# A change to a kernel

A Trainium2 kernel in raw Bass. Each change is traced through the code before it is run; then its result is given, and at the end why.

## The inputs

From the reference program:

~~~python
kernel_name = 'mk_conv_preact_d4_conv_nchw16_r4_758e38'
~~~

The reference program's inputs, by name, type and shape:

~~~text
x: float32 [8, 16, 128, 128]
L0_conv_weights: float32 [16, 16, 3, 3]
L0_conv_biases: float32 [16]
L2_conv_weight: float32 [16, 16, 3, 3]
L3_conv_K: float32 [3, 3, 16, 16]
~~~

## The kernel

This version passes the check below. Parts that the changes do not touch are left out, as marked.

~~~python
import copy
import concourse.bass as bass
import numpy as np
from concourse import mybir
from contextlib import ExitStack
B, C, H, W = 8, 16, 128, 128
G = 8
GC = C // G
EPS = 1e-5
TAPS = 3
WIN = 8
OUT_ROWS = WIN - TAPS + 1
NBLK = -(-H // OUT_ROWS)
LAST_ROW = H + 1 - WIN
OP = OUT_ROWS * C
FULL = (NBLK - 1) * OUT_ROWS
SPLIT_G = [(0, 4), (4, 4), (8, 4), (12, 4), (16, 4), (20, 2)]
NG = len(SPLIT_G)
WN = TAPS * OP
NMAT = 4
ROUNDS = C // (2 * NMAT)
NCHK = C // NMAT
STEPS = 5
K_IDENT = 0
K_SEL = K_IDENT + 128
K_RES = K_SEL + 128
K_TAP = K_RES + WN
K_HOT = K_TAP + TAPS * OUT_ROWS
K_EDGE = K_HOT + G
K_SHARE = K_EDGE + 4
K_ALL = K_SHARE + 4
def window_row(k):
    return OUT_ROWS * k - 1 if k < NBLK - 1 else LAST_ROW
# ... lines 34 to 52 left out
    for dy in range(TAPS):
# ... lines 54 to 62 left out
def at(per, b, n=0):
    return b * per + n
def wait(eng, sem, value):
    if isinstance(value, int) and value <= 0:
        return
    eng.wait_ge(sem, value)
def build(nc, x, w0, b0, w2, w3, consts, y, rows_dram):
    f32, f32r = mybir.dt.float32, mybir.dt.float32r
    ALU, ACT, AX = mybir.AluOpType, mybir.ActivationFunctionType, mybir.AxisListType
    ctx = ExitStack()
    with ctx:
        def sb(name, shape, dt=f32):
            return ctx.enter_context(nc.sbuf_tensor(name, shape, dt))
        def pb(name, shape):
            return ctx.enter_context(nc.psum_tensor(name, shape, f32))
        def sem(name):
            return ctx.enter_context(nc.semaphore(name))
# ... lines 80 to 84 left out
        tap_mask = cst[:, K_TAP:K_TAP + TAPS * OUT_ROWS].rearrange("p (d r) -> p d r", d=TAPS)
# ... lines 86 to 97 left out
        s_toep = sem("s_toep")
# ... lines 99 to 125 left out
        cA, cC = Conv("A", w0), Conv("C", w2)
        cD = Conv("D", w3, cA.d)
        cA1 = copy.copy(cA)
        cA1.win, cA1.d, cA1.out, cA1.w, cA1.scaled = cC.win, cC.d, cC.out, cC.w, cC.scaled
        cA1.col = sb("col_A1", [128, 16])
        cA1.mv = sb("mv_A1", [128, 2, 2])
        cA1.bn = sb("bn_A1", [128, NBLK // 3 + 1, 6])
        s_pad = sem("pad_C_ready")
        bias = sb("bias", [OP, 1])
        x1 = sb("x1", [H, C, W])
        x2 = sb("x2", [H, C, W])
        DN = sb("DN", [H, C, W])
# ... lines 138 to 142 left out
        R = [[sb(f"R{s}{j}", [128, NMAT, 128]) for j in range(2)] for s in range(2)]
        V = [sb(f"V{ch}", [128, NMAT, 128]) for ch in range(NCHK)]
        U = [sb(f"U{ch}", [128, NMAT, 128]) for ch in range(NCHK)]
# ... lines 146 to 157 left out
        s_x1 = sem("x1_rows_loaded")
        s_x1_pool = sem("x1_rows_0_loaded_by_pool")
        sB_bn, sB_sum, sB_ve, sB_sd, sB_ready = (sem(f"rows_B_{n}") for n in ("stat", "sum", "var", "sqrt", "ready"))
# ... lines 161 to 183 left out
        s_y = sem("y_stored")
        s_yrow = sem("y_last_row_stored")
        s_y_pool = sem("y_stored_by_pool")
        s_tail = [sem(f"last_win_D{p}_loaded") for p in range(3)]
        block = ctx.enter_context(nc.Block())
        SP_X, POOL_X = (0, 1, 2, 5), (3, 4)
        n_xs_sp = sum(SPLIT_G[g][1] for g in SP_X)
        n_x = NBLK - n_xs_sp
        n_x1 = NBLK
        POOL_ROWS = (1, 4)
        n_x1_pool = sum(SPLIT_G[g][1] for g in POOL_ROWS)
        def x1_moved(b):
            return at(16 * n_x1, b, -16 * n_x1_pool)
        n_xs = NCHK + 2
        n_x2 = NG + 1
        n_x3 = 5
        n_y = NBLK
        def load_x(eng, b, g):
            second = isinstance(b, int) and b == 1
            win = (cA1 if second else cA).win
            by_sp, by_pool = (s_xsp1, s_xpool1) if second else (s_xsp, cA.s_win)
            if second:
                eng.wait_ge(s_zero, 2)
            else:
                wait(eng, cA.s_dl, at(NG, b - 1, g + 1))
            k0, kn = SPLIT_G[g]
            for k in range(k0, k0 + kn):
                h0 = window_row(k)
                lo, hi = max(h0, 0), min(h0 + WIN, H)
                eng.dma_start(win[(lo - h0) * C:(hi - h0) * C, k, :],
                              x[bass.ds(b, 1), :, lo:hi, :].rearrange("b c h w -> (b h) c w"))\
                    .then_inc(by_sp if g in SP_X else by_pool, 16)
        def rows_from_windows(eng, b, g, done=s_x1):
            if g == 0:
                wait(eng, s_keep, at(1, b))
                wait(eng, s_U, at(NCHK, b - 1, 2))
            eng.wait_ge(cA.s_out, at(NG, b, g + 1))
            k0, kn = SPLIT_G[g]
            out = (cA1 if isinstance(b, int) and b == 1 else cA).out
            for k in range(k0, k0 + kn):
                if k < NBLK - 1:
                    eng.dma_start(x1[OUT_ROWS * k:OUT_ROWS * (k + 1), :, :], out[:, k, :])\
                        .then_inc(done, 16)
                else:
                    first = FULL - (LAST_ROW + 1)
                    eng.dma_start(x1[FULL:H, :, :], out[first * C:OP, k, :]).then_inc(s_x1, 16)
        def store_x2(sp, b, ch):
            if ch == 0:
                wait(sp, cC.s_win, at(16 * n_x2, b))
            sp.wait_ge(s_x2, at(NCHK, b, ch + 1))
            cs = slice(NMAT * ch, NMAT * (ch + 1))
            sp.dma_start(rows_dram[1:H + 1, cs, :], x2[:, cs, :]).then_inc(s_xs, 16)
        def store_x2_edges(sp, b):
            sp.wait_ge(s_x2, at(NCHK, b, NCHK))
            sp.dma_start(rows_dram[0:1, :, :], x2[H - 1:H, :, :]).then_inc(s_xs, 16)
            sp.dma_start(rows_dram[H + 1:H + 2, :, :], x2[0:1, :, :]).then_inc(s_xs, 16)
        def load_x2(sp, b, g):
            if g == 0:
                wait(sp, cC.s_dl, at(NG, b))
                if isinstance(b, int) and b == 0:
                    sp.wait_ge(cA.s_dl, 2 * NG)
                sp.wait_ge(s_xs, at(16 * n_xs, b, 16 * n_xs))
            k0, kn = SPLIT_G[g]
            regular = min(kn, NBLK - 1 - k0)
            def windows(first_row, n):
                return bass.AP(tensor=rows_dram.tensor, offset=rows_dram.offset + first_row * C * W,
                               ap=[[W, WIN * C], [OUT_ROWS * C * W, n], [1, W]])
            sp.dma_start(cC.win[:, k0:k0 + regular, :], windows(OUT_ROWS * k0, regular)).then_inc(cC.s_win, 16)
            if regular < kn:
                sp.dma_start(cC.win[:, NBLK - 1:NBLK, :], windows(LAST_ROW + 1, 1)).then_inc(cC.s_win, 16)
        def windows_from_windows(sp, b):
            sp.wait_ge(cC.s_out, at(NG, b, NG))
            wait(sp, cD.s_dl, at(NG, b))
            o, w, last = cC.out, cD.win, NBLK - 1
            above = window_row(last) - OUT_ROWS * (last - 1)
            below = OUT_ROWS * last - (LAST_ROW + 1)
            sp.dma_start(w[C:C + OP, :, :], o[:, :, :]).then_inc(cD.s_win, 16)
            sp.dma_start(w[0:C, 1:last, :], o[OP - C:OP, 0:last - 1, :]).then_inc(cD.s_win, 16)
            sp.dma_start(w[0:C, last, :], o[above * C:(above + 1) * C, last - 1, :]).then_inc(cD.s_win, 16)
            sp.dma_start(w[(WIN - 1) * C:, 0:last - 1, :], o[0:C, 1:last, :]).then_inc(cD.s_win, 16)
            sp.dma_start(w[(WIN - 1) * C:, last - 1, :], o[below * C:(below + 1) * C, last, :])\
                .then_inc(cD.s_win, 16)
        TAIL = [(0, 9, 3), (9, 18, 5), (18, NBLK, NG)]
        def windows_from_windows_last(sp):
            o, w, last = cC.out, cD.win, NBLK - 1
            wait(sp, cD.s_dl, at(NG, B - 1))
            for (k0, k1, groups), s in zip(TAIL, s_tail):
                sp.wait_ge(cC.s_out, at(NG, B - 1, groups))
                sp.dma_start(w[C:C + OP, k0:k1, :], o[:, k0:k1, :]).then_inc(s, 16)
                a0, a1 = max(k0, 1), min(k1, last)
                sp.dma_start(w[0:C, a0:a1, :], o[OP - C:OP, a0 - 1:a1 - 1, :]).then_inc(s, 16)
                b1 = min(k1, last - 1)
                sp.dma_start(w[(WIN - 1) * C:, k0:b1, :], o[0:C, k0 + 1:b1 + 1, :]).then_inc(s, 16)
            above = window_row(last) - OUT_ROWS * (last - 1)
            below = OUT_ROWS * last - (LAST_ROW + 1)
            sp.dma_start(w[0:C, last, :], o[above * C:(above + 1) * C, last - 1, :]).then_inc(s_tail[-1], 16)
            sp.dma_start(w[(WIN - 1) * C:, last - 1, :], o[below * C:(below + 1) * C, last, :])\
                .then_inc(s_tail[-1], 16)
        def store_y(sp, b, groups=range(NG), done=None):
            done = done or s_y
            def rows(lo, hi):
                return y[bass.ds(b, 1), :, lo:hi, :].rearrange("b c h w -> (b h) c w")
            wait(sp, s_ycol, at(1, b, 1))
            if 0 in groups:
                sp.dma_start(rows(H - 1, H), cC.out[OP - C:OP, NBLK - 1, :]).then_inc(s_yrow, 16)
            for g in groups:
                k0, kn = SPLIT_G[g]
                wait(sp, cD.s_out, at(NG, b, g + 1))
                for k in reversed(range(k0, k0 + kn)):
                    if k < NBLK - 1:
                        sp.dma_start(rows(OUT_ROWS * k, OUT_ROWS * (k + 1)), cD.out[:, k, :]).then_inc(done, 16)
                    else:
                        first = FULL - (LAST_ROW + 1)
                        sp.dma_start(rows(FULL, H - 1), cD.out[first * C:OP - C, k, :]).then_inc(done, 16)
        def newton(dve, link, inv, ve, sd, t1, t2):
            link(dve.reciprocal(t1, sd))
            link(dve.tensor_tensor(t2, t1, t1, ALU.mult))
            link(dve.tensor_tensor(t2, t2, ve, ALU.mult))
            link(dve.tensor_scalar(t2, t2, -0.5, 1.5, ALU.mult, ALU.add))
            link(dve.tensor_tensor(inv, t1, t2, ALU.mult))
        class Chain:
            def __init__(self, eng, s, per, b, done=0):
                self.eng, self.s, self.per, self.b, self.n = eng, s, per, b, done
            def __call__(self, ins):
                self.n += 1
                ins.then_inc(self.s, 1)
                self.eng.wait_ge(self.s, at(self.per, self.b, self.n))
        MEAN, NEG, VE, SD, T1, T2, INV, OUTB, DEV, ADD, SPARE, PART, SUM = 0, 1, 2, 3, 4, 5, 6, 7, 8, 10, 12, 13, 14
        def col(c, j, n=1, rows=128):
            return c.col[0:rows, j:j + n]
        NWIN_1, NWIN_2, NWIN_3 = 3, 8, 5
        NWIN = NWIN_1 + NWIN_2 + NWIN_3 + 2
        def is_tail(c, b):
            return c is cD and isinstance(b, int) and b == B - 1
        def shares(dve, link, c, b, main, last):
            rows, j = (OP, 2) if is_tail(c, b) else (128, 0)
            link(dve.tensor_tensor(col(c, PART, rows=rows), last, share[0:rows, j + 1:j + 2], ALU.mult))
            dve.scalar_tensor_tensor(col(c, SUM, rows=rows), main, share[0:rows, j:j + 1],
                                     col(c, PART, rows=rows), ALU.mult, ALU.add).then_inc(c.s_stat, 1)
        def win_stats_1(dve, c, b, *parts):
            n, last = (n_x3 if c is cD else n_x), NBLK // 3
            tail = is_tail(c, b)
            rows, src = (OP, cC.out) if tail else (128, c.win)
            for part in parts:
                turn = b if c is cD or (isinstance(b, int) and b == 0) else b - 1
                if c is cA1 and part < 2:
                    dve.wait_ge(*((s_xsp1, 16 * n_xs_sp), (s_xpool1, 16 * n))[part])
                elif c is cA and part == 0:
                    dve.wait_ge(s_xsp, at(16 * n_xs_sp, turn, 16 * n_xs_sp))
                elif not tail and c is not cA1 and part == (1 if c is cA else 0):
                    dve.wait_ge(c.s_win, at(16 * n, turn, 16 * n))
                for j in (range(3), range(3, 6), range(6, last))[part]:
                    if tail:
                        dve.wait_ge(cC.s_out, at(NG, b, (3 * j + 2) // SPLIT_G[0][1] + 1))
                    dve.bn_stats(c.bn[0:rows, j, :], src[:, 3 * j:3 * j + 3, :])
                if part == 2:
                    link = Chain(dve, c.s_chain, NWIN, b)
                    link(dve.bn_stats(c.bn[0:rows, last, :], src[:, NBLK - 1, :]))
                    dve.memset(col(c, SPARE), 0.0)
                    dve.bn_aggr(c.mv[0:rows, 0, :], c.bn[0:rows, 0:last, :])
                    link(dve.bn_aggr(c.mv[0:rows, 1, :], c.bn[0:rows, last, :]))
                    shares(dve, link, c, b, c.mv[0:rows, 0, 0:1], c.mv[0:rows, 1, 0:1])
                    assert link.n == NWIN_1
        def win_stats_2(dve, c, b):
            link = Chain(dve, c.s_chain, NWIN, b, NWIN_1)
            rows = OP if is_tail(c, b) else 128
            dve.wait_ge(c.s_sum, at(2, b, 1))
            link(dve.tensor_copy(col(c, MEAN), win_ps[:, 0:1]))
            dev2 = col(c, DEV, 2, rows=rows)
            link(dve.tensor_scalar(dev2, c.mv[0:rows, :, 0], col(c, MEAN, rows=rows), None, ALU.subtract))
            link(dve.tensor_tensor(dev2, dev2, dev2, ALU.mult))
            link(dve.tensor_tensor(dev2, dev2, c.mv[0:rows, :, 1], ALU.add))
            shares(dve, link, c, b, col(c, DEV, rows=rows), col(c, DEV + 1, rows=rows))
            if is_tail(c, b):
                dve.wait_ge(s_tail[0], 16 * 3)
                dve.wait_ge(s_tail[2], 16 * 5)
            link(dve.tensor_scalar(col(c, ADD, 2), edge_drop, col(c, MEAN), None, ALU.mult))
            link(dve.tensor_scalar(col(c, NEG), col(c, MEAN), -1.0, None, ALU.mult))
            dve.tensor_scalar(c.win[:, 0, :], c.win[:, 0, :], edge_keep[:, 0:1], col(c, ADD),
                              ALU.mult, ALU.add)
            if c is not cD:
                link(dve.tensor_tensor(col(c, OUTB, rows=OP), col(c, MEAN, rows=OP), bias[:, :], ALU.add))
            else:
                link(dve.tensor_copy(col(c, OUTB), col(c, MEAN)))
            dve.tensor_scalar(c.win[:, NBLK - 1, :], c.win[:, NBLK - 1, :], edge_keep[:, 1:2],
                              col(c, ADD + 1), ALU.mult, ALU.add).then_inc(c.s_fix, 1)
            assert link.n == NWIN_1 + NWIN_2
        def win_stats_3(dve, c, b):
            link = Chain(dve, c.s_chain, NWIN, b, NWIN_1 + NWIN_2)
            dve.wait_ge(c.s_sum, at(2, b, 2))
            dve.tensor_scalar(col(c, VE), win_ps[:, 1:2], EPS, None, ALU.add).then_inc(c.s_ve, 1)
            dve.wait_ge(c.s_sd, at(1, b, 1))
            newton(dve, link, col(c, INV), col(c, VE), col(c, SD), col(c, T1), col(c, T2))
        def win_weights(dve, c, b):
            conv_weights(dve, Chain(dve, c.s_chain, NWIN, b, NWIN - 2), c, b, col(c, INV))
        def conv_weights(dve, link, c, b, inv):
            if c is not cA1:
                wait(dve, c.s_acc, at(NG, b))
            if c is cC and isinstance(b, int) and b == 0:
                dve.wait_ge(cA.s_acc, 2 * NG)
            link(dve.scalar_tensor_tensor(c.scaled[:, :], c.base[:, :], inv, residual, ALU.mult, ALU.add))
            link(dve.tensor_copy(c.w[:, 0, :], c.scaled[:, :]))
            dve.tensor_tensor(c.w[:, 1, :], c.scaled[:, :], c.w[:, 0, :].bitcast(f32), ALU.subtract)\
                .then_inc(c.s_w, 1)
        def low_parts(dve, c, b, g):
            k0, kn = SPLIT_G[g]
            dve.wait_ge(c.s_dh, at(NG, b, g + 1))
            dve.scalar_tensor_tensor(c.d[:, 1, k0:k0 + kn, 1:W + 1], c.win[:, k0:k0 + kn, :], col(c, MEAN),
                                     c.d[:, 0, k0:k0 + kn, 1:W + 1].bitcast(f32),
                                     ALU.subtract, ALU.subtract).then_inc(c.s_dl, 1)
        def high_parts(act, c, b, g):
            k0, kn = SPLIT_G[g]
            if c is cD:
                if isinstance(b, int) and b + 2 >= B:
                    act.wait_ge(cA.s_acc, at(NG, B))
                else:
                    act.wait_ge(cA.s_acc, at(NG, b + 2, g + 1))
            if is_tail(c, b) and g == 0:
                act.wait_ge(s_tail[1], 16 * 3)
            if g == 0:
                act.wait_ge(c.s_fix, at(1, b, 1))
                if c is not cA1:
                    wait(act, c.s_acc, at(NG, b))
                if c is cC and isinstance(b, int) and b == 0:
                    act.wait_ge(cA.s_acc, 2 * NG)
                if c is cA:
                    wait(act, cD.s_acc, at(NG, b - 2))
                if c is cC:
                    act.wait_ge(c.s_win, at(16 * n_x2, b, 16 * n_x2))
            act.activation(c.d[:, 0, k0:k0 + kn, 1:W + 1], c.win[:, k0:k0 + kn, :], ACT.Identity,
                           bias=col(c, NEG)).then_inc(c.s_dh, 1)
        def win_mean(pe, c, b):
            rows = OP if is_tail(c, b) else 128
            pe.wait_ge(c.s_stat, at(2, b, 1))
            pe.matmul(win_ps[:, 0:1], same_group[0:rows, :], col(c, SUM, rows=rows), start=True, stop=True)\
                .then_inc(c.s_sum, 1)
        def win_var(pe, c, b):
            rows = OP if is_tail(c, b) else 128
            pe.wait_ge(c.s_stat, at(2, b, 2))
            pe.matmul(win_ps[:, 1:2], same_group[0:rows, :], col(c, SUM, rows=rows), start=True, stop=True)\
                .then_inc(c.s_sum, 1)
        NROW = 4 + 5
        def row_stats_1(dve, rows, s_bn, half):
            for g in range(half * G // 2, (half + 1) * G // 2):
                ins = dve.bn_stats(st[:, g, :], rows[:, GC * g:GC * (g + 1), :])
            if half == 1:
                ins.then_inc(s_bn, 1)
        def row_stats_2(dve, link, s_bn, s_sum, t, b):
            mean = t[:, 0, :]
            halves = st[:, :, :].rearrange("p g (a t) -> p (g a) t", t=3)
            dve.wait_ge(s_bn, at(2, b, 1))
            dve.wait_ge(s_sum, at(2, b, 1))
            link(dve.tensor_reduce(mean, row_ps[:, 0:2 * G].rearrange("p (g a) -> p g a", a=2), AX.X, ALU.add))
            d, sq = dev[:, 0, :], dev[:, 1, :]
            link(dve.tensor_tensor(d.rearrange("p (g a) -> p g a", a=2),
                                   halves[:, :, 1].rearrange("p (g a) -> p g a", a=2),
                                   mean.unsqueeze(2).broadcast_to([128, G, 2]), ALU.subtract))
            link(dve.scalar_tensor_tensor(sq, d, float(GC * W // 2), d, ALU.mult, ALU.mult))
            dve.tensor_tensor(sq, sq, halves[:, :, 2], ALU.add).then_inc(s_bn, 1)
        def row_stats_3(dve, link, s_sum, s_ve, t, b):
            dve.wait_ge(s_sum, at(2, b, 2))
            link(dve.tensor_reduce(t[:, 4, :], row_ps[:, 2 * G:4 * G].rearrange("p (g a) -> p g a", a=2),
                                   AX.X, ALU.add))
            dve.tensor_scalar(t[:, 2, :], t[:, 4, :], EPS, None, ALU.add).then_inc(s_ve, 1)
        def row_stats_4(dve, link, s_sd, t, b):
            dve.wait_ge(s_sd, at(1, b, 1))
            newton(dve, link, t[:, 1, :], t[:, 2, :], t[:, 3, :], t[:, 4, :], t[:, 5, :])
        def row_mean(pe, s_bn, s_sum, b):
            pe.wait_ge(s_bn, at(2, b, 1))
            pe.matmul(row_ps[:, 0:2 * G], ones_mean[:, :],
                      st[:, :, :].rearrange("p g (a t) -> p (g a) t", t=3)[:, :, 1],
                      start=True, stop=True).then_inc(s_sum, 1)
        def row_var(pe, s_bn, s_sum, b):
            pe.wait_ge(s_bn, at(2, b, 2))
            pe.matmul(row_ps[:, 2 * G:4 * G], ones_var[:, :], dev[:, 1, :], start=True, stop=True)\
                .then_inc(s_sum, 1)
        def conv_group(pe, c, b, g, prev, beside=False):
            k0, kn = SPLIT_G[g]
            if g == 0:
                pe.wait_ge(c.s_w, at(1, b, 1))
            pe.wait_ge(c.s_dl, at(NG, b, g + 1))
            if c is cC:
                pe.wait_ge(s_pad, at(NG, b, g + 1))
            if beside and g < 2:
                pe.wait_ge(s_V0, at(NCHK, b + 1, 2 + g + 1))
            elif g >= 2:
                pe.wait_ge(c.s_out, at(NG, b, g - 1))
            elif prev is not None:
                pe.wait_ge(prev[0].s_out, at(NG, prev[1], NG - 1 + g))
            n = 0
            for dx in range(TAPS):
                for wp, dp in ((0, 0), (0, 1), (1, 0)):
                    ins = pe.matmul(conv_ps[g % 2][0:OP, 0:kn, :], c.w[:, wp, dx * OP:(dx + 1) * OP],
                                    c.d[:, dp, k0:k0 + kn, dx:dx + W], start=n == 0, stop=n == 8)
                    n += 1
            ins.then_inc(c.s_acc, 1)
        def conv_out(act, c, b, g):
            k0, kn = SPLIT_G[g]
            act.wait_ge(c.s_acc, at(NG, b, g + 1))
            if g == 0:
                if c is cA:
                    wait(act, s_x1, x1_moved(b) if not isinstance(b, int) or b else 0)
                if c is cC and isinstance(b, int) and b == 0:
                    act.wait_ge(s_x1, x1_moved(2))
                if c is cC:
                    wait(act, cD.s_win, at(16 * n_x3, b))
                    wait(act, s_ycol, at(1, b))
                    wait(act, s_yrow, at(16, b))
                if c is cD:
                    wait(act, s_y, at(16 * n_y, b))
            wn = W - 1 if c is cD else W
            act.activation(c.out[:, k0:k0 + kn, 0:wn], conv_ps[g % 2][0:OP, 0:kn, 0:wn], ACT.Identity,
                           bias=col(c, OUTB, rows=OP)).then_inc(c.s_out, 1)
        def copy_column(pool, out, in_):
            p, *n = out.shape
            ones = ones_all[0:p, 0:int(np.prod(n))]
            if len(n) == 3:
                ones = ones.rearrange("p (a k o) -> p a k o", a=n[0], o=1)
            else:
                ones = ones.unsqueeze(2)
            return pool.tensor_tensor(out, in_, ones, ALU.mult)
        def y_column(pool, i):
            pool.wait_ge(cC.s_out, at(NG, i, NG))
            wait(pool, s_y, at(16 * n_y, i))
            copy_column(pool, cD.out[:, :, W - 1:W], cC.out[:, :, W - 1:W]).then_inc(s_ycol, 1)
        per_R = NCHK * (STEPS - 1)
        per_V = NCHK * (STEPS - 1)
        per_Vp = NCHK * STEPS
        T_ps = [V_ps[0], V_ps[1], conv_ps[0], conv_ps[1]]
        def n_R(r, k, s):
            return 2 * (STEPS - 1) * r + 2 * k + s + 1
        def n_Vp(r, k, s):
            return 2 * STEPS * r + 2 * k + s + 1
        def sp_cycle(sp, i, prev, nxt, nxt2):
            if prev:
                windows_from_windows(sp, i - 1)
            if nxt2:
                for g in SP_X:
                    load_x(sp, i + 2, g)
            store_x2(sp, i, 0)
            store_x2(sp, i, 1)
            if nxt:
                for g in range(NG):
                    rows_from_windows(sp, i + 1, g)
            store_x2(sp, i, 2)
            store_x2(sp, i, 3)
            store_x2_edges(sp, i)
            for g in range(NG):
                load_x2(sp, i, g)
            if prev:
                store_y(sp, i - 1)
        def pe_gram(pe, b, ch):
            s = ch % 2
            if ch >= 2:
                pe.wait_ge(s_R, at(per_R, b, n_R(0, STEPS - 2, s)))
            for m in range(NMAT):
                ins = pe.matmul(R_ps[s][:, m, :], DN[:, NMAT * ch + m, :], DN[:, NMAT * ch + m, :],
                                start=True, stop=True)
            ins.then_inc(s_Gr, 1)
        def pe_norms(pe, b, prev, nxt):
            wait(pe, s_x2, at(NCHK, b))
            for ch in range(NCHK):
# ... lines 546 to 548 left out
                if ch >= 2:
                    if isinstance(b, int) and b < 2:
                        pe.wait_ge(cA.s_out, at(NG, 1, NG + ch - 3))
                    else:
                        pe.wait_ge(cD.s_out, at(NG, b - 2, NG + ch - 3))
                for m in range(NMAT):
# ... lines 555 to 570 left out
        def pe_step(pe, b, r, k):
            for s in range(2):
# ... lines 573 to 591 left out
                ins.then_inc(s_Vp, 1)
        def pe_cycle(pe, i, prev, nxt, nxt2):
            pe_norms(pe, i, prev, nxt)
            if nxt and prev:
# ... lines 596 to 622 left out
        def pe_end(pe):
            i = B - 1
            for g in range(NG):
                conv_group(pe, cC, i, g, (cD, i - 1))
            win_mean(pe, cD, i)
            win_var(pe, cD, i)
            for g in range(NG):
                conv_group(pe, cD, i, g, (cC, i))
        def act_sqrt(act, s_ve, s_sd, out, in_, b):
            act.wait_ge(s_ve, at(1, b, 1))
            act.activation(out, in_, ACT.Sqrt).then_inc(s_sd, 1)
# ... lines 634 to 645 left out
        def act_step(act, b, r, k, s):
            act.wait_ge(s_Rp, at(per_R, b, n_R(r, k, s)))
            if k > 0:
                act.wait_ge(s_Vp, at(per_Vp, b, n_Vp(r, k - 1, s)))
            act.activation(R[s][(k + 1 + r) % 2][:, :, :], R_ps[s][:, :, :], ACT.Copy).then_inc(s_R, 1)
        def win_sqrt(act, c, b):
            act_sqrt(act, c.s_ve, c.s_sd, col(c, SD), col(c, VE), b)
        def keep_x1(act, b):
            wait(act, s_xs, at(16 * n_xs, b))
            c1 = NMAT * NCHK // 2
            act.activation(x2[:, c1:C, :], x1[:, c1:C, :], ACT.Copy).then_inc(s_keep, 1)
        def act_cycle(act, i, prev, nxt, nxt2):
            act_norms(act, i, prev, nxt)
            for k in range(STEPS - 1):
# ... lines 660 to 692 left out
        def act_end(act):
            i = B - 1
            for g in range(2, NG):
                high_parts(act, cC, i, g)
            for g in range(NG):
                conv_out(act, cC, i, g)
            win_sqrt(act, cD, i)
            for g in range(NG):
                high_parts(act, cD, i, g)
            for g in range(NG):
                conv_out(act, cD, i, g)
        NROW_B = NROW + 1
        perB = NROW_B + 5
        perRC = NROW + 7
        def dve_norms(dve, b, prev, nxt):
# ... lines 708 to 734 left out
            link(dve.tensor_tensor(scl[:, 2, :].rearrange("p (g a) -> p g a", a=GC),
                                   scl[:, 1, :].rearrange("p (g a) -> p g a", a=GC),
                                   tB[:, 4, :].unsqueeze(2).broadcast_to([128, G, GC]), ALU.mult))
            dve.tensor_scalar(scl[:, 3, :], scl[:, 2, :], -1.0, None, ALU.mult).then_inc(s_sc, 1)
            dve_R0(dve, b, 1)
        def dve_R0(dve, b, ch):
# ... lines 741 to 749 left out
        def dve_step(dve, b, r, k, s):
            ch = 2 * r + s
            dve.wait_ge(s_Vp, at(per_Vp, b, n_Vp(r, k, s)))
            if k == 0:
                dve.wait_ge(s_V0s, at(NCHK, b, ch + 1))
                if ch == 0:
                    dve.wait_ge(s_sc, at(1, b, 1))
                for m in range(NMAT):
                    ins = dve.scalar_tensor_tensor(V[ch][:, m, :], V_ps[s][:, m, :],
                                                   scl[:, 3, NMAT * ch + m:NMAT * ch + m + 1],
                                                   U[ch][:, m, :], ALU.mult, ALU.add)
                ins.then_inc(s_V, 1)
            elif k < STEPS - 1:
                dve.wait_ge(s_V, at(per_V, b, n_R(r, k - 1, s)))
                dve.tensor_tensor(V[ch][:, :, :], V_ps[s][:, :, :], V[ch][:, :, :], ALU.add).then_inc(s_V, 1)
            else:
                dve.wait_ge(s_U, at(NCHK, b, ch + 1))
                if ch == 0:
                    wait(dve, s_xs, at(16 * n_xs, b))
                dve.tensor_tensor(x2[:, NMAT * ch:NMAT * (ch + 1), :], V_ps[s][:, :, :],
                                  U[ch][:, :, :], ALU.add).then_inc(s_x2, 1)
        def dve_rows_C_mean(dve, link, b):
            row_stats_2(dve, link, sC_bn, sC_sum, tC, b)
            link(dve.tensor_tensor(pick[:, 0, :], tC[:, 0, :], onehot, ALU.mult))
            link(dve.tensor_reduce(col(cC, MEAN), pick[:, 0, :], AX.X, ALU.add))
            dve.tensor_scalar(col(cC, NEG), col(cC, MEAN), -1.0, None, ALU.mult).then_inc(cC.s_fix, 1)
            link(dve.tensor_copy(col(cC, OUTB), col(cC, MEAN)))
        def dve_rows_C_weights(dve, link, b):
            row_stats_4(dve, link, sC_sd, tC, b)
            link(dve.tensor_tensor(pick[:, 1, :], tC[:, 1, :], onehot, ALU.mult))
            link(dve.tensor_reduce(col(cC, INV), pick[:, 1, :], AX.X, ALU.add))
            conv_weights(dve, link, cC, b, col(cC, INV))
            assert link.n == perRC, link.n
        def dve_rows_B_end(dve, link, b):
            row_stats_4(dve, link, sB_sd, tB, b)
            link(dve.tensor_tensor(tB[:, 4, :], tB[:, 2, :], tB[:, 1, :], ALU.mult))
            assert link.n == NROW_B, link.n
        def dve_cycle(dve, i, prev, nxt, nxt2):
            dve_norms(dve, i, prev, nxt)
            if nxt and prev:
                low_parts(dve, cA, i + 1, 0)
                low_parts(dve, cA, i + 1, 1)
            for k in range(STEPS):
                for s in range(2):
                    dve_step(dve, i, 0, k, s)
                    if nxt and (k, s) == (0, 1) and prev:
                        win_stats_3(dve, cA, i + 1)
                    if nxt and (k, s) == (1, 0) and prev:
                        win_weights(dve, cA, i + 1)
                    if nxt and prev and (1, 1) <= (k, s) <= (3, 0):
                        low_parts(dve, cA, i + 1, 2 * k + s - 1)
                    if prev and (k, s) == (3, 1):
                        win_stats_1(dve, cD, i - 1, 0)
            if prev and nxt:
                win_stats_1(dve, cD, i - 1, 1, 2)
            dve_R0(dve, i, 2)
            dve_R0(dve, i, 3)
            if prev and nxt:
                win_stats_2(dve, cD, i - 1)
            if nxt2:
                win_stats_1(dve, cA, i + 2, 0)
            if prev and nxt:
                win_stats_3(dve, cD, i - 1)
                win_weights(dve, cD, i - 1)
            if not nxt:
                win_stats_1(dve, cD, i - 1, 1, 2)
            for k in range(STEPS):
                for s in range(2):
                    dve_step(dve, i, 1, k, s)
                    if nxt2 and (k, s) in ((0, 1), (1, 0)):
                        win_stats_1(dve, cA, i + 2, 1 + k)
                    if prev and nxt and (k, s) == (1, 1):
                        dve.wait_ge(s_x1, x1_moved(i + 2))
                        row_stats_1(dve, x1, sB_bn, 0)
                    if prev and nxt and (k, s) == (2, 0):
                        row_stats_1(dve, x1, sB_bn, 1)
                    if not nxt and (k, s) == (1, 0):
                        win_stats_2(dve, cD, i - 1)
                    if not nxt and (k, s) == (2, 1):
                        win_stats_3(dve, cD, i - 1)
                    if not nxt and (k, s) == (3, 0):
                        win_weights(dve, cD, i - 1)
                    if prev and (k, s) == (2, 1):
                        low_parts(dve, cD, i - 1, 0)
                    if prev and nxt and (k, s) == (3, 1):
                        link_B = Chain(dve, s_chainB, perB, i + 1)
                        row_stats_2(dve, link_B, sB_bn, sB_sum, tB, i + 1)
                    if prev and (k, s) == (3, 1):
                        low_parts(dve, cD, i - 1, 1)
                    if prev and (k, s) == (4, 0):
                        low_parts(dve, cD, i - 1, 2)
            if not prev:
                dve.wait_ge(s_x1, x1_moved(i + 2))
                row_stats_1(dve, x1, sB_bn, 0)
                row_stats_1(dve, x1, sB_bn, 1)
                link_B = Chain(dve, s_chainB, perB, i + 1)
                row_stats_2(dve, link_B, sB_bn, sB_sum, tB, i + 1)
                dve.wait_ge(sB_bn, at(2, i + 1, 2))
            dve.wait_ge(s_x2, at(NCHK, i, NCHK))
            row_stats_1(dve, x2, sC_bn, 0)
            if nxt:
                row_stats_3(dve, link_B, sB_sum, sB_ve, tB, i + 1)
            row_stats_1(dve, x2, sC_bn, 1)
            if prev:
                low_parts(dve, cD, i - 1, 3)
                low_parts(dve, cD, i - 1, 4)
            link = Chain(dve, s_chainC, perRC, i)
            dve_rows_C_mean(dve, link, i)
            if prev:
                low_parts(dve, cD, i - 1, 5)
            row_stats_3(dve, link, sC_sum, sC_ve, tC, i)
            if nxt:
                dve_rows_B_end(dve, link_B, i + 1)
            dve_rows_C_weights(dve, link, i)
            low_parts(dve, cC, i, 0)
            low_parts(dve, cC, i, 1)
        def dve_end(dve):
            for g in range(2, NG):
                low_parts(dve, cC, B - 1, g)
            win_stats_1(dve, cD, B - 1, 0, 1, 2)
            win_stats_2(dve, cD, B - 1)
# ... lines 871 to 874 left out
        def pool_DN(pool, b):
            pool.wait_ge(sB_bn, at(2, b, 2))
            wait(pool, s_Gr, at(NCHK, b))
            for ch in range(NCHK):
                gs = slice(ch * NMAT // GC, (ch + 1) * NMAT // GC)
                pool.tensor_tensor(
                    DN[:, NMAT * ch:NMAT * (ch + 1), :].rearrange("p (g a) w -> p g (a w)", a=GC),
                    x1[:, NMAT * ch:NMAT * (ch + 1), :].rearrange("p (g a) w -> p g (a w)", a=GC),
                    tB[:, 0, gs].unsqueeze(2).broadcast_to([128, NMAT // GC, GC * W]),
                    ALU.subtract).then_inc(s_DN, 1)
        def pool_pads(pool, b, *groups):
            for g in groups:
                k0, kn = SPLIT_G[g]
                pool.wait_ge(cC.s_dl, at(NG, b, g + 1))
                d = cC.d[:, :, k0:k0 + kn, :]
                copy_column(pool, d[:, :, :, 0:1], d[:, :, :, W:W + 1].bitcast(f32))
                copy_column(pool, d[:, :, :, W + 1:W + 2], d[:, :, :, 1:2].bitcast(f32)).then_inc(s_pad, 1)
        def pool_add(pool, b, ch):
            pool.wait_ge(s_V, at(per_V, b, n_R(ch // 2, STEPS - 2, ch % 2)))
            if ch == 2:
                pool.wait_ge(s_keep, at(1, b, 1))
            kept = x1 if ch < 2 else x2
            pool.tensor_tensor(U[ch][:, :, :], V[ch][:, :, :], kept[:, NMAT * ch:NMAT * (ch + 1), :],
                               ALU.add).then_inc(s_U, 1)
        def pool_cycle(pool, i, prev, nxt, nxt2):
            if prev:
                pool_pads(pool, i - 1, 2, 3, 4, 5)
            for ch in range(NCHK):
                pool.wait_ge(s_sc, at(1, i, 1))
                pool.tensor_tensor(U[ch][:, :, :], V[ch][:, :, :],
                                   scl[:, 2, NMAT * ch:NMAT * (ch + 1)].unsqueeze(2)
                                   .broadcast_to([128, NMAT, 128]), ALU.mult).then_inc(s_V0s, 1)
            if prev:
                y_column(pool, i - 1)
            pool_add(pool, i, 0)
            pool_add(pool, i, 1)
            if nxt2:
                for g in POOL_X:
                    load_x(pool, i + 2, g)
            pool_add(pool, i, 2)
            pool_add(pool, i, 3)
            if nxt:
                pool_DN(pool, i + 1)
            pool_pads(pool, i, 0, 1)
        def cycles(eng, cycle):
            cycle(eng, 0, False, True, True)
            cycle(eng, 1, True, True, True)
            with eng.Fori(2, B - 2) as i:
                cycle(eng, i, True, True, True)
            cycle(eng, B - 2, True, True, False)
            cycle(eng, B - 1, True, False, False)
        def load_taps(sp, c):
            sp.dma_start(c.compact[:, :, :, :].rearrange("p y x c -> p (y x c)"),
                         bass.AP(tensor=c.weights.tensor, offset=c.weights.offset,
                                 ap=[[0, WIN], [TAPS * TAPS * C, C], [1, TAPS * TAPS * C]]))\
                .then_inc(s_wld if c is cA else s_wrest, 16)
        @block.sync
        def _(sp):
            sp.dma_start(cst[:, :], consts).then_inc(s_cst, 16)
            load_taps(sp, cA)
            sp.wait_ge(s_zero, 1)
            for g in SP_X:
                load_x(sp, 0, g)
            load_taps(sp, cC)
            load_taps(sp, cD)
            sp.dma_start(bias[:, :], bass.AP(tensor=b0.tensor, offset=b0.offset,
                                             ap=[[0, OUT_ROWS], [1, C], [1, 1]])).then_inc(s_wrest, 16)
            for g in SP_X:
                load_x(sp, 1, g)
            for g in (0, 2, 3, 5):
                rows_from_windows(sp, 0, g)
            cycles(sp, sp_cycle)
            windows_from_windows_last(sp)
            store_y(sp, B - 1, (0, 2, 4, 5))
            sp.wait_ge(s_y, 16 * (n_y * B - SPLIT_G[1][1] - SPLIT_G[3][1]))
            sp.wait_ge(s_yrow, 16 * B)
        @block.gpsimd
        def _(pool):
            pool.wait_ge(s_zero, 1)
            for g in POOL_X:
                load_x(pool, 0, g)
            pool.memset(ones_mean[:, :], 1.0 / (GC * W)).then_inc(s_init, 1)
            pool.memset(ones_var[:, :], 1.0 / (GC * H * W)).then_inc(s_init, 1)
            pool.memset(ones_all[:, :], 1.0).then_inc(s_init, 1)
            for c in (cA, cA1):
                pool.memset(c.d[:, :, :, 0:1].bitcast(f32), 0.0).then_inc(s_init, 1)
                pool.memset(c.d[:, :, :, W + 1:W + 2].bitcast(f32), 0.0).then_inc(s_init, 1)
            for g in POOL_X:
                load_x(pool, 1, g)
            for g in POOL_ROWS:
                rows_from_windows(pool, 0, g, s_x1_pool)
            pool_DN(pool, 0)
            cycles(pool, pool_cycle)
            pool_pads(pool, B - 1, 2, 3, 4, 5)
            y_column(pool, B - 1)
            store_y(pool, B - 1, (1, 3), s_y_pool)
            pool.wait_ge(s_y_pool, 16 * (SPLIT_G[1][1] + SPLIT_G[3][1]))
        @block.scalar
        def _(act):
            win_sqrt(act, cA, 0)
            for g in range(NG):
                high_parts(act, cA, 0, g)
            for g in range(NG):
                conv_out(act, cA, 0, g)
                if g == 3:
                    high_parts(act, cA1, 1, 0)
                    high_parts(act, cA1, 1, 1)
                if g == 4:
                    win_sqrt(act, cA1, 1)
                    high_parts(act, cA1, 1, 2)
            for g in range(3, NG):
                high_parts(act, cA1, 1, g)
            for g in range(NG):
                conv_out(act, cA1, 1, g)
                if g == 3:
                    act_sqrt(act, sB_ve, sB_sd, tB[:, 3, :], tB[:, 2, :], 0)
            cycles(act, act_cycle)
            act_end(act)
        def first_conv(dve):
            win_stats_1(dve, cA, 0, 0, 1, 2)
            dve.wait_ge(s_wrest, 16 * 3)
            win_stats_2(dve, cA, 0)
            win_stats_3(dve, cA, 0)
            win_weights(dve, cA, 0)
            for g in range(NG):
                low_parts(dve, cA, 0, g)
            win_stats_1(dve, cA1, 1, 0, 1, 2)
            win_stats_2(dve, cA1, 1)
            low_parts(dve, cA1, 1, 0)
            low_parts(dve, cA1, 1, 1)
            win_stats_3(dve, cA1, 1)
            win_weights(dve, cA1, 1)
            for g in range(2, NG):
                low_parts(dve, cA1, 1, g)
        @block.vector
        def _(dve):
            for c in (cA, cA1, cD):
                dve.memset(c.win[:, 0, :], 0.0)
                dve.memset(c.win[:, NBLK - 1, :], 0.0).then_inc(s_zero, 1)
            dve.wait_ge(s_cst, 16)
            dve.wait_ge(s_wld, 16)
            n = 0
            for c in (cA, cC, cD):
                if c is cC:
                    first_conv(dve)
                base = c.base[:, :].rearrange("p (x r c) -> p x r c", x=TAPS, r=OUT_ROWS)
                tmp = c.scaled[:, :].rearrange("p (x r c) -> p x r c", x=TAPS, r=OUT_ROWS)
                for dy in range(TAPS):
                    dve.tensor_tensor(
                        base if dy == 0 else tmp,
                        c.compact[:, dy, :, :].unsqueeze(2).broadcast_to([128, TAPS, OUT_ROWS, C]),
                        tap_mask[:, dy, :].unsqueeze(1).unsqueeze(3).broadcast_to([128, TAPS, OUT_ROWS, C]),
                        ALU.mult).then_inc(s_toep, 1)
                    n += 1
                    dve.wait_ge(s_toep, n)
                    if dy:
                        dve.tensor_tensor(base, base, tmp, ALU.add).then_inc(s_toep, 1)
                        n += 1
                        dve.wait_ge(s_toep, n)
            dve.wait_ge(s_x1, x1_moved(1))
            dve.wait_ge(s_x1_pool, 16 * n_x1_pool)
            row_stats_1(dve, x1, sB_bn, 0)
            row_stats_1(dve, x1, sB_bn, 1)
            link = Chain(dve, s_chainB, perB, 0)
            row_stats_2(dve, link, sB_bn, sB_sum, tB, 0)
            row_stats_3(dve, link, sB_sum, sB_ve, tB, 0)
            dve_rows_B_end(dve, link, 0)
            cycles(dve, dve_cycle)
            dve_end(dve)
        @block.tensor
        def _(pe):
            pe.wait_ge(s_cst, 16)
            pe.wait_ge(s_init, 7)
            win_mean(pe, cA, 0)
            win_var(pe, cA, 0)
            for g in range(NG):
                conv_group(pe, cA, 0, g, None)
                if g == 3:
                    win_mean(pe, cA1, 1)
                if g == 4:
                    win_var(pe, cA1, 1)
            for g in range(NG):
                conv_group(pe, cA1, 1, g, (cA, 0))
                if g == 2:
                    row_mean(pe, sB_bn, sB_sum, 0)
                if g == 3:
                    row_var(pe, sB_bn, sB_sum, 0)
            cycles(pe, pe_cycle)
            pe_end(pe)
def kernel(x, L0_conv_weights, L0_conv_biases, L2_conv_weight, L3_conv_K):
    import concourse.bacc as bacc
    from concourse.bass_utils import run_bass_kernel_spmd
    def taps(w):
        return np.ascontiguousarray(w)
    arrays = {
        "x": np.ascontiguousarray(x),
        "w0": taps(np.transpose(np.asarray(L0_conv_weights), (1, 2, 3, 0))),
        "b0": np.ascontiguousarray(L0_conv_biases),
        "w2": taps(np.transpose(np.asarray(L2_conv_weight)[:, :, ::-1, ::-1], (1, 2, 3, 0))),
        "w3": taps(np.asarray(L3_conv_K).reshape(C, TAPS, TAPS, C)),
        "consts": shape_constants(),
    }
    nc = bacc.Bacc("TRN2", target_bir_lowering=False, num_devices=1)
    args = [nc.dram_tensor(n, a.shape, mybir.dt.from_np(a.dtype), kind="ExternalInput").ap()
            for n, a in arrays.items()]
    y = nc.dram_tensor("y", (B, C, H, W), mybir.dt.float32, kind="ExternalOutput").ap()
    rows_dram = nc.dram_tensor("rows_dram", (H + 2, C, W), mybir.dt.float32, kind="Internal").ap()
    build(nc, *args, y, rows_dram)
    r = run_bass_kernel_spmd(nc, [arrays], core_ids=[0])
    return r.results[0]["y"]
~~~

## The check

Each version is built for the chip and then run in the instruction-level simulator with its race detector on. The run must end, and the outputs must be finite and agree with the reference within bounds. A version can fail by a data race, a semaphore race, a deadlock, NaN or inf, wrong values, a read of memory that it has not written, or a refusal by the build. The simulator fills memory that was never written with NaN and refuses most reads of bytes that still belong to an earlier tile. The race detector takes semaphore waits and drains, with what follows from them, as order. Queue order serves between TensorE's matmuls and transposes, except in the row-tile case below; on another engine it does not order a compute instruction's write after an earlier compute instruction's read, whatever the distance. It also counts as data races, when nothing orders them, two engines on one PSUM bank and 32-partition quadrant, reads included; two matmuls from different row tiles of one tiling mode into one bank and quadrant; and two Pool instructions in which different Q7 cores both read or both write the same 16 partitions, the cores being counted from each operand's start partition. A wait on an engine's compute instruction covers its earlier compute instructions. Most reads of SBUF or PSUM bytes last written under another tensor's name are refused, padding included.

## Change 1, to the kernel above

~~~diff
--- before.py
+++ after.py
@@ -193,7 +193,7 @@
         POOL_ROWS = (1, 4)
         n_x1_pool = sum(SPLIT_G[g][1] for g in POOL_ROWS)
         def x1_moved(b):
-            return at(16 * n_x1, b, -16 * n_x1_pool)
+            return at(16 * n_x1, b, -16 * n_x1_pool * (1 if isinstance(b, int) and b == 1 else 2))
         n_xs = NCHK + 2
         n_x2 = NG + 1
         n_x3 = 5
@@ -213,8 +213,8 @@
                 eng.dma_start(win[(lo - h0) * C:(hi - h0) * C, k, :],
                               x[bass.ds(b, 1), :, lo:hi, :].rearrange("b c h w -> (b h) c w"))\
                     .then_inc(by_sp if g in SP_X else by_pool, 16)
-        def rows_from_windows(eng, b, g, done=s_x1):
-            if g == 0:
+        def rows_from_windows(eng, b, g, done=s_x1, first=0):
+            if g == first:
                 wait(eng, s_keep, at(1, b))
                 wait(eng, s_U, at(NCHK, b - 1, 2))
             eng.wait_ge(cA.s_out, at(NG, b, g + 1))
@@ -225,8 +225,8 @@
                     eng.dma_start(x1[OUT_ROWS * k:OUT_ROWS * (k + 1), :, :], out[:, k, :])\
                         .then_inc(done, 16)
                 else:
-                    first = FULL - (LAST_ROW + 1)
-                    eng.dma_start(x1[FULL:H, :, :], out[first * C:OP, k, :]).then_inc(s_x1, 16)
+                    first_row = FULL - (LAST_ROW + 1)
+                    eng.dma_start(x1[FULL:H, :, :], out[first_row * C:OP, k, :]).then_inc(s_x1, 16)
         def store_x2(sp, b, ch):
             if ch == 0:
                 wait(sp, cC.s_win, at(16 * n_x2, b))
@@ -485,6 +485,7 @@
                     wait(act, s_x1, x1_moved(b) if not isinstance(b, int) or b else 0)
                 if c is cC and isinstance(b, int) and b == 0:
                     act.wait_ge(s_x1, x1_moved(2))
+                    act.wait_ge(s_x1_pool, 2 * 16 * n_x1_pool)
                 if c is cC:
                     wait(act, cD.s_win, at(16 * n_x3, b))
                     wait(act, s_ycol, at(1, b))
@@ -517,14 +518,15 @@
         def sp_cycle(sp, i, prev, nxt, nxt2):
             if prev:
                 windows_from_windows(sp, i - 1)
-            if nxt2:
+            if prev and nxt2:
                 for g in SP_X:
                     load_x(sp, i + 2, g)
             store_x2(sp, i, 0)
             store_x2(sp, i, 1)
             if nxt:
                 for g in range(NG):
-                    rows_from_windows(sp, i + 1, g)
+                    if prev or g not in POOL_ROWS:
+                        rows_from_windows(sp, i + 1, g)
             store_x2(sp, i, 2)
             store_x2(sp, i, 3)
             store_x2_edges(sp, i)
@@ -784,6 +786,19 @@
             row_stats_4(dve, link, sB_sd, tB, b)
             link(dve.tensor_tensor(tB[:, 4, :], tB[:, 2, :], tB[:, 1, :], ALU.mult))
             assert link.n == NROW_B, link.n
+        def stationary(dve, c, dy):
+            base = c.base[:, :].rearrange("p (x r c) -> p x r c", x=TAPS, r=OUT_ROWS)
+            tmp = c.scaled[:, :].rearrange("p (x r c) -> p x r c", x=TAPS, r=OUT_ROWS)
+            n = (cA, cC, cD).index(c) * (2 * TAPS - 1) + (2 * dy if dy else 1)
+            dve.tensor_tensor(
+                tmp if dy else base,
+                c.compact[:, dy, :, :].unsqueeze(2).broadcast_to([128, TAPS, OUT_ROWS, C]),
+                tap_mask[:, dy, :].unsqueeze(1).unsqueeze(3).broadcast_to([128, TAPS, OUT_ROWS, C]),
+                ALU.mult).then_inc(s_toep, 1)
+            dve.wait_ge(s_toep, n)
+            if dy:
+                dve.tensor_tensor(base, base, tmp, ALU.add).then_inc(s_toep, 1)
+                dve.wait_ge(s_toep, n + 1)
         def dve_cycle(dve, i, prev, nxt, nxt2):
             dve_norms(dve, i, prev, nxt)
             if nxt and prev:
@@ -792,6 +807,8 @@
             for k in range(STEPS):
                 for s in range(2):
                     dve_step(dve, i, 0, k, s)
+                    if not prev and 1 <= k <= TAPS:
+                        stationary(dve, (cC, cD)[s], k - 1)
                     if nxt and (k, s) == (0, 1) and prev:
                         win_stats_3(dve, cA, i + 1)
                     if nxt and (k, s) == (1, 0) and prev:
@@ -818,6 +835,12 @@
                     dve_step(dve, i, 1, k, s)
                     if nxt2 and (k, s) in ((0, 1), (1, 0)):
                         win_stats_1(dve, cA, i + 2, 1 + k)
+                    if not prev and (k, s) == (3, 0):
+                        dve.wait_ge(s_x1, x1_moved(i + 2))
+                        dve.wait_ge(s_x1_pool, 2 * 16 * n_x1_pool)
+                        row_stats_1(dve, x1, sB_bn, 0)
+                    if not prev and (k, s) == (3, 1):
+                        row_stats_1(dve, x1, sB_bn, 1)
                     if prev and nxt and (k, s) == (1, 1):
                         dve.wait_ge(s_x1, x1_moved(i + 2))
                         row_stats_1(dve, x1, sB_bn, 0)
@@ -839,9 +862,6 @@
                     if prev and (k, s) == (4, 0):
                         low_parts(dve, cD, i - 1, 2)
             if not prev:
-                dve.wait_ge(s_x1, x1_moved(i + 2))
-                row_stats_1(dve, x1, sB_bn, 0)
-                row_stats_1(dve, x1, sB_bn, 1)
                 link_B = Chain(dve, s_chainB, perB, i + 1)
                 row_stats_2(dve, link_B, sB_bn, sB_sum, tB, i + 1)
                 dve.wait_ge(sB_bn, at(2, i + 1, 2))
@@ -908,7 +928,10 @@
                 y_column(pool, i - 1)
             pool_add(pool, i, 0)
             pool_add(pool, i, 1)
-            if nxt2:
+            if not prev:
+                for g in POOL_ROWS:
+                    rows_from_windows(pool, i + 1, g, s_x1_pool, POOL_ROWS[0])
+            elif nxt2:
                 for g in POOL_X:
                     load_x(pool, i + 2, g)
             pool_add(pool, i, 2)
@@ -943,6 +966,8 @@
                 load_x(sp, 1, g)
             for g in (0, 2, 3, 5):
                 rows_from_windows(sp, 0, g)
+            for g in SP_X:
+                load_x(sp, 2, g)
             cycles(sp, sp_cycle)
             windows_from_windows_last(sp)
             store_y(sp, B - 1, (0, 2, 4, 5))
@@ -964,6 +989,8 @@
             for g in POOL_ROWS:
                 rows_from_windows(pool, 0, g, s_x1_pool)
             pool_DN(pool, 0)
+            for g in POOL_X:
+                load_x(pool, 2, g)
             cycles(pool, pool_cycle)
             pool_pads(pool, B - 1, 2, 3, 4, 5)
             y_column(pool, B - 1)
@@ -977,20 +1004,20 @@
             for g in range(NG):
                 conv_out(act, cA, 0, g)
                 if g == 3:
+                    win_sqrt(act, cA1, 1)
                     high_parts(act, cA1, 1, 0)
                     high_parts(act, cA1, 1, 1)
                 if g == 4:
-                    win_sqrt(act, cA1, 1)
                     high_parts(act, cA1, 1, 2)
             for g in range(3, NG):
                 high_parts(act, cA1, 1, g)
             for g in range(NG):
                 conv_out(act, cA1, 1, g)
-                if g == 3:
+                if g == 5:
                     act_sqrt(act, sB_ve, sB_sd, tB[:, 3, :], tB[:, 2, :], 0)
             cycles(act, act_cycle)
             act_end(act)
-        def first_conv(dve):
+        def first_convs(dve):
             win_stats_1(dve, cA, 0, 0, 1, 2)
             dve.wait_ge(s_wrest, 16 * 3)
             win_stats_2(dve, cA, 0)
@@ -1000,11 +1027,9 @@
                 low_parts(dve, cA, 0, g)
             win_stats_1(dve, cA1, 1, 0, 1, 2)
             win_stats_2(dve, cA1, 1)
-            low_parts(dve, cA1, 1, 0)
-            low_parts(dve, cA1, 1, 1)
             win_stats_3(dve, cA1, 1)
             win_weights(dve, cA1, 1)
-            for g in range(2, NG):
+            for g in range(NG):
                 low_parts(dve, cA1, 1, g)
         @block.vector
         def _(dve):
@@ -1013,24 +1038,9 @@
                 dve.memset(c.win[:, NBLK - 1, :], 0.0).then_inc(s_zero, 1)
             dve.wait_ge(s_cst, 16)
             dve.wait_ge(s_wld, 16)
-            n = 0
-            for c in (cA, cC, cD):
-                if c is cC:
-                    first_conv(dve)
-                base = c.base[:, :].rearrange("p (x r c) -> p x r c", x=TAPS, r=OUT_ROWS)
-                tmp = c.scaled[:, :].rearrange("p (x r c) -> p x r c", x=TAPS, r=OUT_ROWS)
-                for dy in range(TAPS):
-                    dve.tensor_tensor(
-                        base if dy == 0 else tmp,
-                        c.compact[:, dy, :, :].unsqueeze(2).broadcast_to([128, TAPS, OUT_ROWS, C]),
-                        tap_mask[:, dy, :].unsqueeze(1).unsqueeze(3).broadcast_to([128, TAPS, OUT_ROWS, C]),
-                        ALU.mult).then_inc(s_toep, 1)
-                    n += 1
-                    dve.wait_ge(s_toep, n)
-                    if dy:
-                        dve.tensor_tensor(base, base, tmp, ALU.add).then_inc(s_toep, 1)
-                        n += 1
-                        dve.wait_ge(s_toep, n)
+            for dy in range(TAPS):
+                stationary(dve, cA, dy)
+            first_convs(dve)
             dve.wait_ge(s_x1, x1_moved(1))
             dve.wait_ge(s_x1_pool, 16 * n_x1_pool)
             row_stats_1(dve, x1, sB_bn, 0)
@@ -1049,16 +1059,15 @@
             win_var(pe, cA, 0)
             for g in range(NG):
                 conv_group(pe, cA, 0, g, None)
+                if g == 2:
+                    win_mean(pe, cA1, 1)
                 if g == 3:
-                    win_mean(pe, cA1, 1)
+                    win_var(pe, cA1, 1)
+            for g in range(NG):
+                conv_group(pe, cA1, 1, g, (cA, 0))
                 if g == 4:
-                    win_var(pe, cA1, 1)
-            for g in range(NG):
-                conv_group(pe, cA1, 1, g, (cA, 0))
-                if g == 2:
                     row_mean(pe, sB_bn, sB_sum, 0)
-                if g == 3:
-                    row_var(pe, sB_bn, sB_sum, 0)
+            row_var(pe, sB_bn, sB_sum, 0)
             cycles(pe, pe_cycle)
             pe_end(pe)
 def kernel(x, L0_conv_weights, L0_conv_biases, L2_conv_weight, L3_conv_K):
~~~

### Trace

**Step 1, the diff in order.**
- `x1_moved`: subtracts 16·8 for b = 1 and 2·16·8 otherwise (semaphore `s_x1`).
- `rows_from_windows`: gains `first`; a local is renamed.
- `conv_out`: new wait `s_x1_pool` ≥ 256 for `cC`, b = 0.
- `sp_cycle`: cycle 0 no longer loads image 2 and leaves row groups 1 and 4 to Pool.
- New helper `stationary(dve, c, dy)`: writes `c.base` and `c.scaled`, increments and waits on `s_toep`.
- `dve_cycle`: cycle 0 calls `stationary` for `cC` and `cD`; the row statistics of image 1 move into the second round.
- `pool_cycle`: cycle 0 moves rows of image 1 (`x1`, `s_x1_pool`) instead of loading image 2.
- Sync and Pool preambles: `load_x` of image 2 added.
- ScalarE: `win_sqrt(cA1)` and `act_sqrt` move.
- VectorE preamble: `first_convs` reordered; the inline build loop is replaced by three calls for `cA`.
- TensorE: `win_mean`, `win_var`, `row_mean` and `row_var` move.

**Step 2, the `s_x1` counts.** SP moves groups 0, 2, 3, 5 of image 0, which is 4+4+4+2 = 14 windows, or 224. `x1_moved(1)` = 352 − 128 = 224. In cycle 0 SP moves another 14, total 448, and `x1_moved(2)` = 704 − 256 = 448. Cycle 1 moves all 22: 800 = `x1_moved(3)` = 1056 − 256. A symbolic b takes the factor 2 as well, so later images agree. These counts are consistent.

**Step 3, Pool's rows of image 1.** Could Pool overwrite `x1` while image 0 is still read? Group 1 equals `first`, so Pool waits for `s_keep` ≥ 1 and `s_U` ≥ 2; group 4 follows those waits on the same sequencer. ScalarE's copy and Pool's two `x1` additions are thereby complete. Pool's earlier `pool_DN` reads are covered by the wait on its own later `s_U` instruction. VectorE then waits for `dve.wait_ge(s_x1_pool, 2 * 16 * n_x1_pool)` = 256 before reading, and ScalarE has the same wait before it overwrites `cC.out`, which is `cA1.out`. `pool_DN(1)` waits for `sB_bn` ≥ 4, which VectorE raises after those waits. The new row moves are ordered.

**Step 4, image 2 loaded earlier.** `load_x(·, 2, g)` waits `cA.s_dl` ≥ 6 + g + 1. `cA1` is a copy, so it shares `s_dl`, and all image 0 low parts make the first 6. Readers of `cA.win` for image 0 are therefore done. SP brings 14 windows on `s_xsp`, Pool 8 on `s_win`; `win_stats_1(cA, 2)` uses turn 1 and asks for 448 and 256. Both totals match.

**Step 5, preamble order across ScalarE, VectorE and TensorE.** Does `win_sqrt(cA1, 1)` after `conv_out` group 3 close a cycle? It needs `s_ve` from `win_stats_3(cA1)`, which needs `win_var`, issued by TensorE after group 3 of image 0. That needs `s_stat` 4, from `win_stats_2`, which needs `win_mean`, issued after group 2. None of these needs a later ScalarE instruction. TensorE groups 4 and 5 need `s_out` 3 and 4, both given before the square root.

Then `row_mean` sits after `cA1` group 4 and needs VectorE's row statistics. Those follow `low_parts(cA1, 5)`, whose high parts ScalarE issues before `conv_out(cA1)`. Group 5 needs `s_out` 10, and `act_sqrt` comes after `conv_out` group 5. No cycle appears in the preamble.

**Step 6, operands of `stationary`.** `cC.scaled` is also `cA1.scaled`. The last read for image 1 is the subtraction in `conv_weights`. VectorE's later `Chain` links in `row_stats_2` wait on later VectorE instructions, which cover it before cycle 0 writes `tmp`. The Trainium skill's Vector page warns that same-engine reads after writes need a semaphore; here every product is followed by a `s_toep` wait before the sum. `cC.compact` and `cD.compact` are covered by `s_wrest` ≥ 48 in `first_convs`.

**Step 7, the `s_toep` values.** The single declaration is `s_toep = sem("s_toep")`, shared by all three convolutions. The helper computes
`n = (cA, cC, cD).index(c) * (2 * TAPS - 1) + (2 * dy if dy else 1)`, so the offset is 0, 5 or 10.
- `cA`, preamble: dy = 0 waits 1; dy = 1 waits 2, then 3; dy = 2 waits 4, then 5. The real count after each is 1, 2, 3, 4, 5. Good.
- The offsets for `cC` (6 to 10) and `cD` (11 to 15) fit a run in which all of `cC` precedes all of `cD`.

Does cycle 0 run them in that order? The calls are `stationary(dve, (cC, cD)[s], k - 1)` inside `for k ... for s in range(2)`, which alternates:
- k = 1, s = 0: `cC`, dy = 0. Count goes 5 → 6; wait for 6. Passes.
- k = 1, s = 1: `cD`, dy = 0. n = 2·5 + 1 = 11. Count goes 6 → 7; `dve.wait_ge(s_toep, 11)`.

**Step 8, can anything else supply the missing four?** The next increments are `cC` dy = 1 at k = 2, later on VectorE's own queue and behind this wait. The only printed increments of `s_toep` are in `stationary`. Bodies of `dve_norms`, `dve_R0` and others are left out, but the passing version counted exactly 1 to 15 with its own n, all before `cycles`, and an increment placed in a cycle 0 body before this wait would have no printed consumer. The wait therefore holds on every schedule.

**Step 9, what follows from the stop.** VectorE stays in `dve_cycle(0)` after `dve_step(0, 0, 1, 1)`. Later `s_V` and `s_x2` increments never come, so `pool_add`, `store_x2` and SP's final waits cannot finish.

**Step 10, weighing.** Row moves, early loads and the preamble reorder close by their own waits. The certain fault is the alternation of `cC` and `cD` against thresholds laid out for a sequential build: 7 reached, 11 demanded, with the remaining increments behind the same wait. No printed line gives an earlier race or wrong read. The forecast is that the run hangs in cycle 0.

Verdict before the run: it deadlocks (chance of passing: 3 in 100).

### Result

The version deadlocked.

~~~text
DeadlockException: Deadlock detected!
simulate(): machine quiescent with 42 timeline(s) still parked — deadlock:
  core 0 I-1239: parked on SemWait { wait: SyncWait { sync_type: semaphore, id: 175, ant_name: Some("R_product"), wait_mode: sem_ge_imm, wait_value: Some(8), wait_reg: None }, receive_overhead_ns: 4 }
  core 0 I-127: parked on SemWait { wait: SyncWait { sync_type: semaphore, id: 182, ant_name: Some("x2_ready"), wait_mode: sem_ge_imm, wait_value: Some(1), wait_reg: None }, receive_overhead_ns: 0 }
  core 0 I-2217: parked on SemWait { wait: SyncWait { sync_type: semaphore, id: 106, ant_name: Some("s_toep"), wait_mode: sem_ge_imm, wait_value: Some(11), wait_reg: None }, receive_overhead_ns: 11 }
  core 0 I-4337: parked on SemWait { wait: SyncWait { sync_type: semaphore, id: 178, ant_name: Some("V_ready"), wait_mode: sem_ge_imm, wait_value: Some(5), wait_reg: None }, receive_overhead_ns: 29 }
[cut]
~~~

## Trying a fix

Step 7 found this fault: the message's parked wait on `s_toep` with value 11 is `cD`, dy = 0, at count 7. The thresholds must follow the alternating calls: 6; 7; 8, 9; 10, 11; 12, 13; 14, 15.

~~~diff
--- before.py
+++ after.py
@@ -790,5 +790,9 @@
             base = c.base[:, :].rearrange("p (x r c) -> p x r c", x=TAPS, r=OUT_ROWS)
             tmp = c.scaled[:, :].rearrange("p (x r c) -> p x r c", x=TAPS, r=OUT_ROWS)
-            n = (cA, cC, cD).index(c) * (2 * TAPS - 1) + (2 * dy if dy else 1)
+            if c is cA:
+                n = 2 * dy if dy else 1
+            else:
+                turn = (cC, cD).index(c)
+                n = 4 * (dy + 1) + 2 * turn if dy else 2 * TAPS + turn
             dve.tensor_tensor(
                 tmp if dy else base,
~~~

Every product and sum now waits for exactly the count it brings: 1 to 5 for `cA`, then 6 to 15 across the alternating `cC` and `cD` calls, so VectorE passes cycle 0. No instruction moves. The remaining risk is a second fault hidden by the stop, in the earlier row statistics or the loads of image 2, against left-out parts of `act_cycle` and `pe_cycle`. The printed counts and waits agree, so a pass is likely. Chance of passing: 86 in 100.

The patched version passed the check.

The run confirms the renumbering and shows no second fault in this check; the patched version was not run on a chip. The patch cures the fault: counts 6 to 15 now follow issue order, with no wait removed and the alternation, early loads and row moves kept. "The thresholds must follow the alternating calls" is too strong: calling all of `cC` and then all of `cD` in `dve_cycle` would also fit the old thresholds.

## Why change 1 failed

The rule comes from the code: a wait needs a count that increments not held behind it can bring. The old loop was safe because its running `n` rose in issue order, all of `cC` before `cD`. Computing `n` from the convolution's place in a list dropped that tie. The Trainium skill's page on debugging hangs names unsatisfiable semaphore waits as a usual cause, so a chip would hang too (not run).

The trace in hindsight. The forecast of the failing run was right, by the real cause. Steps 7 and 8 decided it, and they hold. Step 8 leaned on left-out bodies in supposing that they hold no `s_toep` increment that could fill the gap; the printed park at 11 settles that none did. The patched version keeps the row moves, early loads and preamble reorder of steps 2 to 6, and its pass supports their closing in the simulator.

To carry over. When a running semaphore count is replaced by a threshold computed from a position, list the calls in issue order and compare the real count with each wait, above all where two users of one semaphore are interleaved.
